# A change to a kernel

A Trainium2 kernel in raw Bass. Each change is traced through the code before it is run; then its result is given, and at the end why.

## The inputs

From the reference program:

~~~python
kernel_name = 'mk_xattn_ffn_d1_seqx_r4_d2e700'
~~~

The reference program's inputs, by name, type and shape:

~~~text
x: float32 [4, 512, 256]
ctx_1024: float32 [4, 64, 256]
L0_xattn_Wq: float32 [256, 256]
L0_xattn_bq: float32 [256]
L0_xattn_Wk: float32 [256, 256]
L0_xattn_bk: float32 [256]
L0_xattn_Wv: float32 [256, 256]
L0_xattn_bv: float32 [256]
L0_xattn_We: float32 [256, 256]
L0_xattn_be: float32 [256]
L0_ffn_router_w: float32 [256, 8]
L0_ffn_router_b: float32 [8]
L0_ffn_expert_up: float32 [8, 1024, 256]
L0_ffn_expert_down: float32 [8, 256, 1024]
~~~

## The kernel

This version passes the check below. Parts that the changes do not touch are left out, as marked.

~~~python
from contextlib import ExitStack
import concourse.bass as bass
from concourse import mybir
from concourse.alu_op_type import AluOpType as ALU
F32 = mybir.dt.float32
F32R = mybir.dt.float32r
BF16 = mybir.dt.bfloat16
I32 = mybir.dt.int32
U32 = mybir.dt.uint32
ACT = mybir.ActivationFunctionType
AX_X = mybir.AxisListType.X
P = 128
B, L, D = 4, 512, 256
S, H, HE = 64, 16, 16
NE, FF, TOPK = 8, 1024, 2
T = B * L
LT = L // P
NTOK = T // P
# ... lines 19 to 35 stand in the diff
NCONST = _at
EARLY = CONST["sel"][0]
def constants():
    import numpy as np
    c = np.zeros((P, NCONST), np.float32)
    p = np.arange(P)
    def part(name):
        a, b = CONST[name]
        return c[:, a:b]
# ... lines 45 to 51 left out
    for r in range(32):
        for j in range(8):
            sel[r, j] = (r % H) == 2 * j + p // S
        head = 8 * (r // 2 % 2) + 2 * (r // 4 % 4) + r % 2
        for k in range(KD):
            feat[r, k] = head == 8 * k + p // HE
# ... lines 58 to 67 stand in the diff
    part("expert")[:] = np.arange(NE)
    return c
def build(nc, x, ctx_t, ctx_t2, wq, wk, wv, we, bqk, bv, be, router_w, router_b, up, down, const, out, rows):
    with ExitStack() as ctx:
        def sb(name, shape, dt=F32):
            return ctx.enter_context(nc.sbuf_tensor(name, shape, dt))
        def ps(name, shape, dt=F32):
            return ctx.enter_context(nc.psum_tensor(name, shape, dt))
        def sem(name):
            return ctx.enter_context(nc.semaphore(name))
        cst = sb("cst", [P, NCONST])
        def c(name):
            a, b = CONST[name]
            return cst[:, a:b]
        sel_r = sb("sel_r", [P, 8, P], F32R)
        feat_r = sb("feat_r", [P, KD, P], F32R)
        zero_r = sb("zero_r", [P, P], F32R)
# ... lines 85 to 96 left out
        kT_h, kT_l = sb("kT_h", [P, KD, B * S]), sb("kT_l", [P, KD, B * S])
        v_all = sb("v_all", [P, B, D])
        xall = sb("xall", [P, NTOK, D])
        stat1 = sb("stat1", [P, NTOK, 6])
        mv1 = sb("mv1", [P, NTOK, 2])
        var1 = sb("var1", [P, NTOK])
# ... lines 103 to 110 stand in the diff
        nmxT = sb("nmxT", [P, L], F32R)
        prob = sb("prob", [P, 4, L])
        wraw = prob
        av = sb("av", [P, KD, L])
        den = sb("den", [P, L])
# ... lines 116 to 123 left out
        xr = sb("xr", [P, LT, XROW])
        x2T = sb("x2T", [P, LT, KD, P])
# ... lines 126 to 137 left out
        pk = sb("pk", [P, TOPK, LT, NE])
        rank = sb("rank", [P, TOPK * LT])
        cmp = sb("cmp", [P, TOPK * LT, COLS - 1])
        ltile, lrow, key, val = (sb(n, [P, TOPK * LT]) for n in ("ltile", "lrow", "key", "val"))
# ... lines 142 to 191 stand in the diff
            sem(n) for n in "v_nmh v_nml v_rden v_rdh v_rdl v_att v_at v_x1".split())
        v_stat2, v_var2, v_xn2, v_lg, v_pr, v_top, v_mk, v_msum = (
# ... lines 194 to 213 stand in the diff
            x_t = x.rearrange("(t p) d -> p t d", p=P)
            sp.dma_start(xall[:, 0:LT, :], x_t[:, 0:LT, :]).then_inc(d_x0, 16)
            sp.dma_start(cst[:, 0:EARLY], const[:, 0:EARLY]).then_inc(d_const, 16)
# ... lines 217 to 224 left out
            sp.dma_start(xall[:, LT:NTOK, :], x_t[:, LT:NTOK, :]).then_inc(d_x, 16)
            sp.dma_start(raw_w(2), rows_of(wv)).then_inc(d_v, 16)
            sp.dma_start(ctxT2[:, :, :, :].rearrange("p k b s -> p k (b s)"), rows_of(ctx_t2)).then_inc(d_v, 16)
            sp.dma_start(raw_w(3), rows_of(we)).then_inc(d_we, 16)
            sp.dma_start(cst[:, EARLY:NCONST], const[:, EARLY:NCONST]).then_inc(d_sel, 16)
            sp.wait_ge(g_rw, 1)
            sp.dma_start(rw[:, :, 0:NE], rows_of(router_w)).then_inc(d_w, 16)
# ... lines 232 to 243 stand in the diff
                sp.dma_start(raw01[:, 0, :], up[bass.ds(i, 1)].rearrange("a p n -> (a p) n")).then_inc(d_raw01, 16)
                sp.dma_start(raw01[:, 1, :], down[bass.ds(i, 1)].rearrange("a p n -> (a p) n")).then_inc(d_raw01, 16)
            def store(g):
                sp.wait_ge(v_x1, 2 * g + 2)
                sp.dma_start(out[bass.ds(g * L, L), :].rearrange("(t p) d -> p t d", p=P),
                             xall[:, bass.ds(g * LT, LT), :]).then_inc(d_x1, 16)
                sp.wait_ge(v_comb, g + 1)
                sp.dma_start(rows[bass.ds(g * L, L), :].rearrange("(t p) d -> p t d", p=P),
                             xr[:, :, :]).then_inc(d_rows, 16)
            load01(0)
            with sp.Fori(1, B) as i:
                load01(i)
                store(i - 1)
            store(B - 1)
# ... lines 258 to 264 stand in the diff
                    .then_inc(d_rawd, 16)
        @block.gpsimd
        def _(pool):
            g = nc.gpsimd
            g.memset(rw[:, :, :], 0.0).then_inc(g_rw, 1)
            g.memset(prime[:, 3:4], 0.0).then_inc(g_zero, 1)
# ... lines 271 to 276 stand in the diff
                pool.wait_ge(a_at, KD * b + 2)
                g.tensor_tensor(at_l[:, 1, :], av[:, 1, :], at_h[:, 1, :].bitcast(F32), ALU.subtract)\
                    .then_inc(g_at, 1)
# ... lines 280 to 323 left out
            pool.wait_ge(g_zero, 4)
            key_blocks(0)
            pool.wait_ge(d_w, 64)
            residual(0)
            value_blocks(0)
# ... lines 329 to 336 stand in the diff
                att_low(i - 1)
                halves_rstd2(i - 1)
                value_blocks(i)
                low01(i)
# ... lines 341 to 391 stand in the diff
            def attention_constants():
                act.wait_ge(d_const, 16)
                a.activation(upper_bf[:, :], c("upper"), ACT.Identity).then_inc(a_const, 1)
                a.activation(ones_bf[:, :], c("ones"), ACT.Identity).then_inc(a_const, 1)
                act.wait_ge(d_sel, 16)
# ... lines 397 to 502 left out
            rden_turn(B - 1)
            att_high(B - 1)
# ... lines 505 to 564 stand in the diff
            v.memset(seen[:, :], 0.0).then_inc(v_seen, 1)
            v.memset(seen_bf[:, :], 0.0).then_inc(v_seen, 1)
            def settle(n):
                v.memset(prime[:, n:n + 1], 0.0)
# ... lines 569 to 810 left out
            dve.wait_ge(p_fin, 1)
            v.tensor_scalar(slot[:, 0:NE * COLS], bankM[:, 0:NE * COLS], c("spare"), None, ALU.add)\
                .then_inc(v_slot, 1)
            v.tensor_scalar(slot[:, NE * COLS:MAPC], c("iota")[:, 0:32], 0.0, c("spare"), ALU.mult, ALU.add)\
                .then_inc(v_slot, 1)
            dve.wait_ge(v_done, 1)
# ... lines 817 to 926 stand in the diff
            ident = c("ident")
            def three(out_, left_h, left_l, right_h, right_l, first, last):
                mm(out_, left_h, right_h, start=first, stop=False)
                mm(out_, left_h, right_l, start=False, stop=False)
                return mm(out_, left_l, right_h, start=False, stop=last)
            def keys():
                pe.wait_ge(d_k, 48)
                for k in range(KD):
                    for d in range(KD):
                        last = mm(bankC[:, k, 0:B * S], wraw[:, 1, d * D + k * P:d * D + (k + 1) * P], ctxT[:, d, :],
                                  start=(d == 0), stop=(d == KD - 1))
                    last.then_inc(p_kv, 1)
            def values_of_two(n):
                pe.wait_ge(d_v, 32)
                for h in range(2):
                    for d in range(KD):
                        last = mm(bankA[:, n, h * D:(h + 1) * D], ctxT2[:, d, 2 * n + h, :],
                                  wraw[:, 2, d * D:(d + 1) * D], start=(d == 0), stop=(d == KD - 1))
                last.then_inc(p_kv, 1)
            def x_turn(b, n):
                if not (isinstance(b, int) and b == 0 and n == 0):
                    pe.wait_ge(v_xT, 2 * b + n)
                for t in range(2):
                    pe.wait_ge(v_xn, LT * b + 2 * n + t + 1)
                    for k in range(KD):
                        o = (t * KD + k) * P
                        last = nc.tensor.transpose(bankB1[:, o:o + P], xn[:, 2 * n + t, k * P:(k + 1) * P], ident)
                last.then_inc(p_xT, 1)
            def project_q(b):
# ... lines 956 to 958 left out
                for k in (1, 0):
# ... lines 960 to 962 left out
                    for d in range(KD):
                        last = three(bankB[k][:, :], wq_h[:, d, o], wq_l[:, d, o], xnT_h[:, d, :], xnT_l[:, d, :],
# ... lines 965 to 978 left out
            def max_turn(b):
                pe.wait_ge(v_nml, b + 1)
                for t in range(LT):
                    last = nc.tensor.transpose(bankC[:, 2, t * P:(t + 1) * P], nmx[:, t, :], ident)
# ... lines 983 to 1007 left out
            def den_turn(b):
                pe.wait_ge(a_den, b + 1)
                pe.wait_ge(a_av, KD * b + 1)
                for t in range(LT):
                    last = nc.tensor.transpose(bankA[:, 0, t * P:(t + 1) * P], den[:, t * P:(t + 1) * P], ident)
# ... lines 1013 to 1045 left out
            def logits(b):
                pe.wait_ge(v_x1, 2 * b + 2)
                for k in range(KD):
                    for t in range(LT):
                        pe.wait_ge(a_x2T, 2 * b + t // 2 + 1)
                        last = mm(bankB0[32 * t:32 * t + 32, 0:P], rw[:, k, :], x2T[:, t, k, :],
# ... lines 1052 to 1056 left out
            def positions(b, counts):
# ... lines 1058 to 1061 left out
                if last_batch:
                    everyone = counts[:, LT * NE:(LT + 1) * NE]
                    mm(everyone, ones_bf[:, :], seen_bf[:, :], start=True, stop=False, skip_group_check=True)
                    for t in range(LT):
                        mm(everyone, ones_bf[:, :], msum_bf[:, t, :], start=False, stop=(t == LT - 1),
                           skip_group_check=True)
# ... lines 1068 to 1074 left out
            def slots(b, half):
                for q in range(4 * half, 4 * half + 4):
                    pe.wait_ge(v_hot, 8 * b + q + 1)
                    pe.wait_ge(v_put, 8 * b + q + 1)
                    mm(bankM[:, 0:P], hot[:, q % 4, :], put[:, q % 4, :], start=False, stop=False,
                       skip_group_check=True).then_inc(p_map, 1)
# ... lines 1081 to 1138 left out
            pe.wait_ge(v_done, 1)
            slots(B - 1, 0)
# ... lines 1141 to 1215 stand in the diff
    from concourse.bass_utils import run_bass_kernel_spmd
    a = {k: np.asarray(v_) for k, v_ in inputs.items()}
    ctx_ = a["ctx_1024"]
    up = a["L0_ffn_expert_up"].transpose(0, 2, 1).reshape(2 * NE, P, FF)
    down = a["L0_ffn_expert_down"].transpose(0, 2, 1).reshape(NE, 2, 4, P, D).transpose(0, 1, 3, 2, 4)
# ... lines 1221 to 1237 left out
    rows = nc.dram_tensor("rows", (T + P, XROW), F32, kind="Internal").ap()
# ... lines 1239 to 1241 left out
~~~

## The check

Each version is built for the chip and then run in the instruction-level simulator with its race detector on. The run must end, and the outputs must be finite and agree with the reference within bounds. A version can fail by a data race, a semaphore race, a deadlock, NaN or inf, wrong values, a read of memory that it has not written, or a refusal by the build. The simulator fills memory that was never written with NaN and refuses most reads of bytes that still belong to an earlier tile.

## Change 1, to the kernel above

~~~diff
--- before.py
+++ after.py
@@ -19,17 +19,18 @@
 KD = D // P
 KF = FF // P
 MINT = 2
-NT = T * TOPK // P + MINT * (NE - TOPK)
-NTAB = NT + 3
 EPS = 1e-5
 SCALE = HE ** -0.5
 XROW = D + NE
 COLS = NTOK
 MAPC = NE * COLS + 32
+SPARE = NE * COLS
+UNITS = COLS // 2
+W2 = 2 * P
 _at = 0
 CONST = {}
 for _name, _n in (("ident", P), ("iota", P), ("upper", P), ("ones", P), ("head", 8), ("densel", 2 * 32),
-                  ("tile", 1), ("tile2", 1), ("step", COLS - 1), ("flip", NE), ("token", NTOK), ("spare", 1),
+                  ("step", COLS - 1), ("token", NTOK), ("spare", 1),
                   ("power", 16), ("expert", NE), ("sel", 8 * P), ("feat", KD * P)):
     CONST[_name] = (_at, _at + _n)
     _at += _n
@@ -58,10 +59,7 @@
     for k in range(2):
         for h in range(2):
             part("densel").reshape(P, 2, 32)[h * S:(h + 1) * S, k, 2 * k + h] = 1
-    part("tile")[:] = p[:, None]
-    part("tile2")[:] = p[:, None] - 2
     part("step")[:] = P * np.arange(1, COLS)
-    part("flip")[:] = [0] + [1 if e % 2 else -1 for e in range(1, NE)]
     part("token")[:] = P * np.arange(NTOK) + p[:, None] - T
     part("spare")[:] = T + p[:, None]
     part("power")[:] = -0.5
@@ -103,8 +101,9 @@
         rstd1 = sb("rstd1", [P, NTOK])
         xn = sb("xn", [P, LT, D])
         xnT_h, xnT_l = sb("xnT_h", [P, KD, L], F32R), sb("xnT_l", [P, KD, L], F32R)
-        q_h, q_l = sb("q_h", [P, KD, L], F32R), sb("q_l", [P, KD, L], F32R)
-        kbd_h, kbd_l = sb("kbd_h", [P, KD, 8, S], F32R), sb("kbd_l", [P, KD, 8, S], F32R)
+        qk_h, qk_l = sb("qk_h", [P, 2, KD, L], F32R), sb("qk_l", [P, 2, KD, L], F32R)
+        q_h, q_l = qk_h[:, 0, :, :], qk_l[:, 0, :, :]
+        kbd_h, kbd_l = (part[:, 1, :, :].rearrange("p k (h s) -> p k h s", h=8) for part in (qk_h, qk_l))
         vbd = sb("vbd", [P, 8, 32])
         nmax = sb("nmax", [P, LT, H])
         nmx = sb("nmx", [P, LT, P])
@@ -142,50 +141,40 @@
         hot = sb("hot", [P, 4, P], F32R)
         put = sb("put", [P, 4, P], F32R)
         slot = sb("slot", [P, MAPC], I32)
-        ntile, tend, tbeg = (sb(n, [P, NE]) for n in ("ntile", "tend", "tbeg"))
+        ntile, nunit, uend = (sb(n, [P, NE]) for n in ("ntile", "nunit", "uend"))
         big = sb("big", [P, NE, COLS - 1])
-        on = sb("on", [P, NE])
-        onb = sb("onb", [P, NE])
-        onf = sb("onf", [P, NE])
-        onf2 = sb("onf2", [P, NE])
-        te1, tb, tone, tsec, tlt, par2, tsp, traw, pair = (
-            sb(n, [P, 1]) for n in ("te1", "tb", "tone", "tsec", "tlt", "par2", "tsp", "traw", "pair"))
-        pack = sb("pack", [P, 8])
-        tab = sb("tab", [8, NTAB], I32)
-        w_i, tcol_i, split_i, te_i, tpar_i = (tab[i:i + 1, :] for i in range(5))
-        nt_i = tab[5:6, 0:1]
+        tab = sb("tab", [1, 2 * NE + 1], I32)
         raw01 = sb("raw01", [P, 2, 1024])
         up_w = sb("up_w", [P, 2, 2, KD, FF], F32R)
         dn_w = sb("dn_w", [P, 2, KF, 2, D], F32R)
         idx_g = sb("idx_g", [P, 2], I32)
-        idx_s = sb("idx_s", [P, 1], I32)
-        gate = sb("gate", [P, NTAB])
+        idx_s = sb("idx_s", [P, 2], I32)
+        gate = sb("gate", [P, 2, 2, NE])
         prime = sb("prime", [P, 14])
+        spot = sb("spot", [1, 10])
         raw = xall[:, :, :].rearrange("p t d -> p (t d)")
-        hbuf = raw01[:, 0, :]
-        y = x2T[:, 0, :, :].rearrange("p k l -> p (k l)")
-        osb = x2T[:, 1, :, :].rearrange("p k l -> p (k l)")
-        xT_h, xT_l = xnT_h[:, 0, 0:D], xnT_l[:, 0, 0:D]
-        hT_h = q_h[:, :, :].rearrange("p k l -> p (k l)")
-        hT_l = q_l[:, :, :].rearrange("p k l -> p (k l)")
+        hbuf = raw01[:, :, :].rearrange("p a n -> p (a n)")
+        y = x2T[:, 0:2, :, :].rearrange("p t k l -> p t (k l)")
+        xT_h, xT_l = xnT_h[:, 0, :], xnT_l[:, 0, :]
+        hT_h, hT_l = (part[:, :, :, :].rearrange("p a k l -> p (a k l)") for part in (qk_h, qk_l))
         bankM = ps("bankM", [P, 512])
         bankA = ps("bankA", [P, 2, 512])
         bankB0 = ps("bankB0", [P, 512])
         bankB1 = ps("bankB1", [P, 512])
         bankC = ps("bankC", [P, 3, 512])
         bankB = [bankB0, bankB1]
-        d_const, d_sel, d_x0, d_x, d_zero = (sem(n) for n in ("d_const", "d_sel", "d_x0", "d_x", "d_zero"))
+        d_const, d_sel, d_x0, d_x = (sem(n) for n in ("d_const", "d_sel", "d_x0", "d_x"))
         d_k, d_q, d_v, d_we, d_w = (sem(n) for n in ("d_k", "d_q", "d_v", "d_we", "d_w"))
         d_x1, d_rows = sem("d_x1"), sem("d_rows")
         d_raw01, d_rawu, d_rawd = sem("d_raw01"), sem("d_rawu"), sem("d_rawd")
-        d_gather = [sem("d_gather0"), sem("d_gather1")]
+        d_gather = sem("d_gather")
         d_add = sem("d_add")
         a_const, a_wsplit, a_k, a_v, a_xT, a_q, a_nmT, a_exp = (
             sem(n) for n in "a_const a_wsplit a_k a_v a_xT a_q a_nmT a_exp".split())
         a_av, a_den, a_rdT, a_at, a_x2T, a_ex, a_lgT, a_w01 = (
             sem(n) for n in "a_av a_den a_rdT a_at a_x2T a_ex a_lgT a_w01".split())
-        a_fxT, a_fhT, a_gelu, a_osb, a_whi = (
-            sem(n) for n in "a_fxT a_fhT a_gelu a_osb a_whi".split())
+        a_fxT, a_gelu, a_y, a_whi = (
+            sem(n) for n in "a_fxT a_gelu a_y a_whi".split())
         v_wsplit, v_k, v_stat1, v_var1, v_xn, v_xT, v_q, v_max = (
             sem(n) for n in "v_wsplit v_k v_stat1 v_var1 v_xn v_xT v_q v_max".split())
         v_nmh, v_nml, v_rden, v_rdh, v_rdl, v_att, v_at, v_x1 = (
@@ -194,20 +183,36 @@
             sem(n) for n in "v_stat2 v_var2 v_xn2 v_lg v_pr v_top v_mk v_msum".split())
         v_seen, v_comb, v_mbf, v_mtot, v_pos, v_key, v_hot, v_put = (
             sem(n) for n in "v_seen v_comb v_mbf v_mtot v_pos v_key v_hot v_put".split())
-        v_pack, v_tab, v_slot, v_done, v_fxT, v_gate, v_fhT, v_y = (
-            sem(n) for n in "v_pack v_tab v_slot v_done v_fxT v_gate v_fhT v_y".split())
-        v_wlo, = (
-            sem(n) for n in "v_wlo".split())
+        v_tab, v_slot, v_done, v_fxT, v_gate, v_fhh, v_fhT, v_y0, v_si, v_wlo = (
+            sem(n) for n in "v_tab v_slot v_done v_fxT v_gate v_fhh v_fhT v_y0 v_si v_wlo".split())
         g_zero, g_kbd, g_vbd, g_rstd1, g_res, g_rstd2, g_rw, g_w01 = (
             sem(n) for n in "g_zero g_kbd g_vbd g_rstd1 g_res g_rstd2 g_rw g_w01".split())
-        g_gi, g_si, g_at, g_vb = (
-            sem(n) for n in "g_gi g_si g_at g_vb".split())
+        g_gi, g_at, g_vb = (
+            sem(n) for n in "g_gi g_at g_vb".split())
         p_kv, p_xT, p_q, p_s, p_nmT, p_sT, p_av, p_denT = (
             sem(n) for n in "p_kv p_xT p_q p_s p_nmT p_sT p_av p_denT".split())
         p_rdT, p_bc, p_proj, p_x2T, p_lg, p_pos, p_map, p_lgT = (
             sem(n) for n in "p_rdT p_bc p_proj p_x2T p_lg p_pos p_map p_lgT".split())
-        p_fin, p_tab, p_fxT, p_fhT, p_up, p_dn = (
-            sem(n) for n in "p_fin p_tab p_fxT p_fhT p_up p_dn".split())
+        p_fin, p_fxT, p_up, p_dn = (
+            sem(n) for n in "p_fin p_fxT p_up p_dn".split())
+        def tiles_of(eng, e):
+            return eng.value_load(tab[0:1, bass.ds(e, 1)], min_val=MINT, max_val=COLS)
+        def units_before(eng, e):
+            return 0 if isinstance(e, int) and e == 0 else \
+                eng.value_load(tab[0:1, bass.ds(NE + e, 1)], min_val=1, max_val=NE * UNITS)
+        def every_expert(eng, expert):
+            expert(0, 0, None)
+            with eng.Fori(0, NE // 2 - 1) as i:
+                expert(2 * i + 1, 1, 0)
+                expert(2 * i + 2, 0, 1)
+            expert(NE - 1, 1, None)
+        def later_units(eng, tiles, pair, single):
+            with eng.Fori(1, UNITS) as u:
+                with eng.If(tiles > 2 * u):
+                    with eng.If(tiles > 2 * u + 1):
+                        pair(u)
+                    with eng.Else():
+                        single(u)
         block = ctx.enter_context(nc.Block())
         @block.sync
         def _(sp):
@@ -232,12 +237,6 @@
             sp.dma_start(bv_b[:, :], bv.rearrange("(a n) -> a n", a=1).broadcast_to([P, D])).then_inc(d_w, 16)
             sp.dma_start(be_b[:, :], be.rearrange("(a n) -> a n", a=1).broadcast_to([P, D])).then_inc(d_w, 16)
             sp.dma_start(rb[:, :], router_b.rearrange("(a n) -> a n", a=1).broadcast_to([P, NE])).then_inc(d_w, 16)
-            sp.wait_ge(g_zero, 2)
-            zeros = zero_r[:, :].bitcast(F32)
-            zeros_d = zeros.rearrange("p (a n) -> p a n", a=1).broadcast_to([P, KD, P])
-            sp.dma_start(rows[T:T + P, 0:D].rearrange("p (a n) -> p a n", a=KD), zeros_d).then_inc(d_zero, 16)
-            sp.dma_start(rows[T:T + P, D:XROW], zeros[:, 0:NE]).then_inc(d_zero, 16)
-            sp.dma_start(out[T:T + P, :].rearrange("p (a n) -> p a n", a=KD), zeros_d).then_inc(d_zero, 16)
             def load01(i):
                 if not (isinstance(i, int) and i == 0):
                     sp.wait_ge(g_w01, 2 * i)
@@ -258,7 +257,7 @@
             sp.wait_ge(d_x1, 16 * B)
             for e in range(2, NE):
                 if e > 2:
-                    sp.wait_ge(v_wlo, 8 + 4 * (e - 2))
+                    sp.wait_ge(v_wlo, 16 + 8 * (e - 2))
                 sp.dma_start(raw[:, 0:2048].rearrange("p (h n) -> p h n", h=2), up[2 * e:2 * e + 2].rearrange("h p n -> p h n"))\
                     .then_inc(d_rawu, 16)
                 sp.dma_start(raw[:, 2048:4096].rearrange("p (h n) -> p h n", h=2), down[2 * e:2 * e + 2].rearrange("h p n -> p h n"))\
@@ -271,6 +270,12 @@
             g.memset(zero_r[:, :].bitcast(F32), 0.0).then_inc(g_zero, 1)
             g.memset(nmx[:, :, :], 0.0).then_inc(g_zero, 1)
             g.memset(rdm[:, :, :], 0.0).then_inc(g_zero, 1)
+            pool.wait_ge(g_zero, 2)
+            zeros = zero_r[:, :].bitcast(F32)
+            zeros_d = zeros.rearrange("p (a n) -> p a n", a=1).broadcast_to([P, KD, P])
+            g.dma_start(rows[T:T + P, 0:D].rearrange("p (a n) -> p a n", a=KD), zeros_d).then_inc(d_add, 16)
+            g.dma_start(rows[T:T + P, D:XROW], zeros[:, 0:NE]).then_inc(d_add, 16)
+            g.dma_start(out[T:T + P, :].rearrange("p (a n) -> p a n", a=KD), zeros_d).then_inc(d_add, 16)
             def rstd(out_, var_, n):
                 return g.tensor_tensor(out_, var_, c("power")[:, 0:n], ALU.pow)
             def att_low(b):
@@ -329,8 +334,8 @@
             pool.wait_ge(v_var1, 2)
             rstd(rstd1[:, LT:NTOK], var1[:, LT:NTOK], NTOK - LT).then_inc(g_rstd1, 1)
             low01(0)
-            def settle():
-                g.tensor_tensor(prime[0:1, 2:3], prime[0:1, 3:4], prime[0:1, 3:4], ALU.add)
+            def settle(n):
+                g.tensor_tensor(spot[0:1, n:n + 1], prime[0:1, 3:4], prime[0:1, 3:4], ALU.add)
             with pool.Fori(1, B) as i:
                 key_blocks(i)
                 residual(i)
@@ -341,51 +346,52 @@
             halves_rstd2(B - 1)
             pool.wait_ge(v_slot, 2)
             pool.wait_ge(d_rows, 16 * B)
-            pool.wait_ge(d_zero, 48)
+            pool.wait_ge(d_add, 48)
             pool.wait_ge(d_x1, 16 * B)
-            def gather(t, ring, nth, col=None):
-                if col is None:
-                    col = pool.value_load(tcol_i[:, bass.ds(t, 1)], min_val=0, max_val=MAPC - 1)
-                if not (isinstance(t, int) and t < 2):
-                    pool.wait_ge(d_gather[ring], 16 * nth)
-                g.tensor_copy(idx_g[:, ring:ring + 1], slot[:, bass.ds(col, 1)]).then_inc(g_gi, 1)
-                pool.wait_ge(g_gi, t + 1)
-                if not (isinstance(t, int) and t < 2):
-                    pool.wait_ge(p_fxT, t - 1)
-                    pool.wait_ge(v_gate, t - 1)
-                settle()
-                g.indirect_dma_start(xr[:, ring, :], None, rows, bass.IndirectOffsetOnAxis(idx_g[:, ring:ring + 1], 0),
-                                     bounds_check=T + P - 1).then_inc(d_gather[ring], 16)
-            def add(t):
-                col = pool.value_load(tcol_i[:, bass.ds(t, 1)], min_val=0, max_val=MAPC - 1)
-                if not (isinstance(t, int) and t == 0):
-                    pool.wait_ge(d_add, 16 * t)
-                g.tensor_copy(idx_s[:, :], slot[:, bass.ds(col, 1)]).then_inc(g_si, 1)
-                pool.wait_ge(g_si, t + 1)
-                pool.wait_ge(v_y, t + 1)
-                settle()
-                g.indirect_dma_start(out, bass.IndirectOffsetOnAxis(idx_s[:, 0:1], 0), y, None,
+            def address(n, col):
+                if not (isinstance(n, int) and n == 0):
+                    pool.wait_ge(d_gather, 32 * n)
+                    settle(2)
+                g.tensor_copy(idx_g[:, :], slot[:, bass.ds(col, 2)]).then_inc(g_gi, 1)
+            def gather(n, t):
+                if t == 0:
+                    pool.wait_ge(g_gi, n + 1)
+                    if not (isinstance(n, int) and n == 0):
+                        pool.wait_ge(p_fxT, n)
+                        pool.wait_ge(v_gate, n)
+                    settle(4)
+                g.indirect_dma_start(xr[:, t, :], None, rows, bass.IndirectOffsetOnAxis(idx_g[:, t:t + 1], 0),
+                                     bounds_check=T + P - 1).then_inc(d_gather, 16)
+            def add(n, t, mark=8):
+                if t == 0:
+                    pool.wait_ge(v_si, n)
+                pool.wait_ge(d_add, 32 * n + 16 + 16 * t)
+                pool.wait_ge(a_y, 2 * n + 1 + t)
+                settle(mark + t)
+                g.indirect_dma_start(out, bass.IndirectOffsetOnAxis(idx_s[:, t:t + 1], 0), y[:, t, :], None,
                                      bounds_check=T + P - 1, compute_op=ALU.add).then_inc(d_add, 16)
-            gather(0, 0, 0, col=0)
-            gather(1, 1, 0, col=1)
+            def gather_and_add(n, col):
+                address(n, col)
+                for t in range(2):
+                    gather(n, t)
+                    add(n, t)
+            address(0, 0)
+            gather(0, 0)
+            gather(0, 1)
             pool.wait_ge(v_tab, 1)
-            nt = pool.value_load(nt_i, min_val=MINT * NE, max_val=NT)
-            gather(2, 0, 1)
-            gather(3, 1, 1)
-            add(0)
-            with pool.Fori(1, NT // 2) as u:
-                t = 2 * u
-                with pool.If(nt > t):
-                    gather(t + 2, 0, u + 1)
-                    add(t - 1)
-                    with pool.If(nt > t + 1):
-                        gather(t + 3, 1, u + 1)
-                        add(t)
-                        with pool.If(nt < t + 3):
-                            add(t + 1)
-                    with pool.Else():
-                        add(t)
-            pool.wait_ge(d_add, 16 * nt)
+            def expert(e, buf, prep):
+                tiles, before = tiles_of(pool, e), units_before(pool, e)
+                def unit(u):
+                    gather_and_add(before + u, e * COLS + 2 * u)
+                if not (isinstance(e, int) and e == 0):
+                    unit(0)
+                later_units(pool, tiles, unit, unit)
+            every_expert(pool, expert)
+            units = units_before(pool, NE)
+            gather_and_add(units, SPARE)
+            for t in range(2):
+                add(units + 1, t, 6)
+            pool.wait_ge(d_add, 32 * units + 80)
         @block.scalar
         def _(act):
             a = nc.scalar
@@ -505,60 +511,61 @@
             x2_turn(B - 1)
             logit_copy(B - 1)
             router_exp(B - 1)
-            a.activation(prime[:, 0:1], c("ones")[:, 0:1], ACT.Gelu).then_inc(a_whi, 8)
-            def x_high_f(t):
-                act.wait_ge(p_fxT, t + 1)
-                a.activation(xT_h, bankA[:, 0, 0:D], ACT.Identity).then_inc(a_fxT, 1)
-            def h_high(t):
-                for n in range(2):
-                    act.wait_ge(p_fhT, 2 * t + n + 1)
-                    a.activation(hT_h[:, n * 512:(n + 1) * 512], bankB[n][:, :], ACT.Identity).then_inc(a_fhT, 1)
-            def gelu(t, n):
-                act.wait_ge(p_up, 2 * t + n + 1)
-                a.activation(hbuf[:, n * 512:(n + 1) * 512], bankC[:, n, :], ACT.Gelu).then_inc(a_gelu, 1)
-            def low_part(t):
-                act.wait_ge(p_dn, t + 1)
-                act.wait_ge(v_gate, t + 1)
-                a.activation(osb, bankC[:, 2, D:2 * D], ACT.Identity, scale=gate[:, bass.ds(t, 1)]).then_inc(a_osb, 1)
-            def weights_high(sp_e, other, nraw, half):
-                with act.If(sp_e > 1):
-                    act.wait_ge(d_rawd if half else d_rawu, 16 * nraw)
-                    for n in range(2):
-                        if half:
-                            a.activation(dn_w[:, bass.ds(other, 1), 4 * n:4 * n + 4, 0, :].rearrange("p a c n -> p (a c) n"),
-                                 raw[:, 2048 + n * 1024:2048 + (n + 1) * 1024].rearrange("p (c n) -> p c n", c=4), ACT.Identity)\
-                                     .then_inc(a_whi, 1)
-                        else:
-                            a.activation(up_w[:, 0, bass.ds(other, 1), n, :], raw[:, n * FF:(n + 1) * FF], ACT.Identity)\
-                                .then_inc(a_whi, 1)
+            act.wait_ge(v_y0, 1)
+            a.activation(prime[:, 0:1], c("ones")[:, 0:1], ACT.Gelu).then_inc(a_y, 4)
+            def x_high_f(n):
+                act.wait_ge(p_fxT, n + 1)
+                a.activation(xT_h, bankA[:, 0, :], ACT.Identity).then_inc(a_fxT, 1)
+            def weights_high(e, buf, pieces):
+                for q in pieces:
+                    act.wait_ge(d_rawd if q >= 4 else d_rawu, 16 * (e - 1))
+                    src = raw[:, q * 512:(q + 1) * 512]
+                    if q >= 4:
+                        a.activation(dn_w[:, buf, 2 * q - 8:2 * q - 6, 0, :], src.rearrange("p (c n) -> p c n", c=2),
+                                     ACT.Identity).then_inc(a_whi, 1)
+                    else:
+                        a.activation(up_w[:, 0, buf, q // 2, (q % 2) * 512:(q % 2 + 1) * 512], src, ACT.Identity)\
+                            .then_inc(a_whi, 1)
+            def gelu(n, b, inc):
+                act.wait_ge(p_up, 4 * n + inc * (b + 1))
+                a.activation(hbuf[:, b * 512:(b + 1) * 512], bankC[:, b % 3, :], ACT.Gelu).then_inc(a_gelu, inc)
             x_high_f(0)
-            gelu(0, 0)
-            x_high_f(1)
-            gelu(0, 1)
-            h_high(0)
             act.wait_ge(v_tab, 1)
-            nt = act.value_load(nt_i, min_val=MINT * NE, max_val=NT)
-            def tile(t):
-                gelu(t, 0)
-                x_high_f(t + 1)
-                gelu(t, 1)
-                split = act.value_load(split_i[:, bass.ds(t, 1)], min_val=2, max_val=127)
-                sp_e, other, nraw = split // 16, 1 - split % 2, split // 2 % 8
-                weights_high(sp_e, other, nraw, 0)
-                low_part(t - 1)
-                h_high(t)
-                weights_high(sp_e, other, nraw, 1)
-            tile(1)
-            with act.Fori(1, NT // 2) as u:
-                t = 2 * u
-                with act.If(nt > t):
-                    tile(t)
-                    with act.If(nt > t + 1):
-                        tile(t + 1)
-                        with act.If(nt < t + 3):
-                            low_part(t + 1)
-                    with act.Else():
-                        low_part(t)
+            def expert(e, buf, prep):
+                tiles, before = tiles_of(act, e), units_before(act, e)
+                def gate_of(n, t):
+                    return gate_flat[:, bass.ds((n % 2) * 2 * NE + t * NE + e, 1)]
+                def result(n, t, inc):
+                    act.wait_ge(p_dn, 2 * n + t + inc)
+                    act.wait_ge(v_gate, n + 1)
+                    act.wait_ge(d_add, 32 * n + 80)
+                    a.activation(y[:, t, :], bankB[t][:, 0:D], ACT.Identity, scale=gate_of(n, t))\
+                        .then_inc(a_y, inc)
+                def pair(u, ahead=None):
+                    n = before + u
+                    gelu(n, 0, 1)
+                    gelu(n, 1, 1)
+                    if ahead is not None:
+                        weights_high(e + 1, ahead, (0,))
+                    gelu(n, 2, 1)
+                    if ahead is not None:
+                        weights_high(e + 1, ahead, (1,))
+                    gelu(n, 3, 1)
+                    x_high_f(n + 1)
+                    if ahead is not None:
+                        weights_high(e + 1, ahead, range(2, 8))
+                    result(n, 0, 1)
+                    result(n, 1, 1)
+                def single(u):
+                    n = before + u
+                    gelu(n, 0, 2)
+                    gelu(n, 1, 2)
+                    x_high_f(n + 1)
+                    result(n, 0, 2)
+                pair(0, prep)
+                later_units(act, tiles, pair, single)
+            gate_flat = gate[:, :, :, :].rearrange("p r t e -> p (r t e)")
+            every_expert(act, expert)
         @block.vector
         def _(dve):
             v = nc.vector
@@ -817,110 +824,79 @@
             v.tensor_reduce(ntile[:, :], big[:, :, :], AX_X, ALU.add).then_inc(v_done, 1)
             dve.wait_ge(v_done, 2)
             v.tensor_scalar(ntile[:, :], ntile[:, :], 1.0, float(MINT), ALU.add, ALU.max).then_inc(v_done, 1)
-            dve.wait_ge(v_done, 3)
-            v.tensor_tensor_scan(tend[:, :], c("ones")[:, 0:NE], ntile[:, :], 0.0, ALU.mult, ALU.add)\
+            v.tensor_reduce(nunit[:, :], big[:, :, 1:COLS - 1:2], AX_X, ALU.add).then_inc(v_done, 1)
+            dve.wait_ge(v_done, 4)
+            v.tensor_scalar(nunit[:, :], nunit[:, :], 1.0, None, ALU.add).then_inc(v_done, 1)
+            dve.wait_ge(v_done, 5)
+            v.tensor_tensor_scan(uend[:, :], c("ones")[:, 0:NE], nunit[:, :], 0.0, ALU.mult, ALU.add)\
                 .then_inc(v_done, 1)
-            dve.wait_ge(v_done, 4)
-            v.tensor_tensor(tbeg[:, :], tend[:, :], ntile[:, :], ALU.subtract).then_inc(v_done, 1)
-            dve.wait_ge(v_done, 5)
-            v.tensor_scalar(on[:, :], tbeg[:, :], c("tile"), None, ALU.is_le).then_inc(v_done, 1)
-            v.scalar_tensor_tensor(out=onb[:, :], in0=tbeg[:, :], scalar=c("tile"), in1=tbeg[:, :],
-                                   op0=ALU.is_le, op1=ALU.mult).then_inc(v_done, 1)
-            v.scalar_tensor_tensor(out=onf[:, :], in0=tbeg[:, :], scalar=c("tile"), in1=c("flip"),
-                                   op0=ALU.is_le, op1=ALU.mult).then_inc(v_done, 1)
-            v.scalar_tensor_tensor(out=onf2[:, :], in0=tbeg[:, :], scalar=c("tile2"), in1=c("flip"),
-                                   op0=ALU.is_le, op1=ALU.mult).then_inc(v_done, 1)
-            v.tensor_copy(pack[:, 5:8], tend[:, NE - 1:NE].broadcast_to([P, 3])).then_inc(v_done, 1)
-            dve.wait_ge(v_done, 9)
-            v.tensor_reduce(te1[:, :], on[:, :], AX_X, ALU.add).then_inc(v_done, 1)
-            v.tensor_reduce(tb[:, :], onb[:, :], AX_X, ALU.max).then_inc(v_done, 1)
-            v.tensor_reduce(pack[:, 4:5], onf[:, :], AX_X, ALU.add).then_inc(v_done, 1)
-            v.tensor_reduce(par2[:, :], onf2[:, :], AX_X, ALU.add).then_inc(v_done, 1)
-            dve.wait_ge(v_done, 12)
-            v.tensor_scalar(tone[:, :], tb[:, :], -1.0, c("tile"), ALU.mult, ALU.add).then_inc(v_done, 1)
-            v.tensor_scalar(tlt[:, :], te1[:, :], float(NE) - 0.5, None, ALU.is_lt).then_inc(v_done, 1)
-            v.tensor_scalar(pack[:, 3:4], te1[:, :], -1.0, None, ALU.add).then_inc(v_done, 1)
-            dve.wait_ge(v_done, 16)
-            v.tensor_scalar(tsec[:, :], tone[:, :], 1.0, tlt[:, :], ALU.is_equal, ALU.mult).then_inc(v_done, 1)
-            v.scalar_tensor_tensor(out=pair[:, :], in0=pack[:, 4:5], scalar=2.0, in1=par2[:, :],
-                                   op0=ALU.mult, op1=ALU.add).then_inc(v_done, 1)
-            dve.wait_ge(v_done, 17)
-            v.scalar_tensor_tensor(out=pack[:, 1:2], in0=pack[:, 3:4], scalar=float(COLS), in1=tone[:, :],
-                                   op0=ALU.mult, op1=ALU.add).then_inc(v_done, 1)
-            dve.wait_ge(v_done, 18)
-            v.tensor_tensor(tsp[:, :], te1[:, :], tsec[:, :], ALU.mult).then_inc(v_done, 1)
-            dve.wait_ge(v_done, 19)
-            v.scalar_tensor_tensor(out=pack[:, 0:1], in0=pack[:, 3:4], scalar=4.0, in1=pair[:, :],
-                                   op0=ALU.mult, op1=ALU.add).then_inc(v_done, 1)
-            dve.wait_ge(v_done, 21)
-            v.tensor_scalar(traw[:, :], tsp[:, :], -1.0, 1.0, ALU.add, ALU.max).then_inc(v_done, 1)
-            v.scalar_tensor_tensor(out=tsp[:, :], in0=tsp[:, :], scalar=16.0, in1=pack[:, 4:5],
-                                   op0=ALU.mult, op1=ALU.add).then_inc(v_done, 1)
-            dve.wait_ge(v_done, 24)
-            v.scalar_tensor_tensor(out=pack[:, 2:3], in0=traw[:, :], scalar=2.0, in1=tsp[:, :],
-                                   op0=ALU.mult, op1=ALU.add).then_inc(v_pack, 1)
-            dve.wait_ge(p_tab, 1)
-            v.tensor_copy(tab[:, :], bankA[0:8, 1, 0:NTAB]).then_inc(v_tab, 1)
-            def x_low_f(t, ring, nth):
-                e = 0 if isinstance(t, int) and t < MINT else dve.value_load(te_i[:, bass.ds(t, 1)], min_val=0, max_val=NE - 1)
-                dve.wait_ge(d_gather[ring], 16 * (nth + 1))
-                v.tensor_copy(gate[:, bass.ds(t, 1)], xr[:, ring, bass.ds(D + e, 1)]).then_inc(v_gate, 1)
-                dve.wait_ge(a_fxT, t + 1)
-                v.tensor_tensor(xT_l, bankA[:, 0, 0:D], xT_h.bitcast(F32), ALU.subtract).then_inc(v_fxT, 1)
-            def h_low(t):
-                for n in range(2):
-                    dve.wait_ge(a_fhT, 2 * t + n + 1)
-                    o = slice(n * 512, (n + 1) * 512)
-                    v.tensor_tensor(hT_l[:, o], bankB[n][:, :], hT_h[:, o].bitcast(F32), ALU.subtract)\
-                        .then_inc(v_fhT, 1)
-            def result(t):
-                dve.wait_ge(a_osb, t + 1)
-                if not (isinstance(t, int) and t == 0):
-                    dve.wait_ge(d_add, 16 * t)
-                v.scalar_tensor_tensor(out=y, in0=bankC[:, 2, 0:D], scalar=gate[:, bass.ds(t, 1)],
-                                           in1=osb, op0=ALU.mult, op1=ALU.add).then_inc(v_y, 1)
-            def weights_low(e, other, half):
-                with dve.If(e > 1):
-                    for n in range(2):
-                        dve.wait_ge(a_whi, 4 * e + 2 * half + n + 1)
-                        settle(10 + 2 * half + n)
-                        if half:
-                            dst = dn_w[:, bass.ds(other, 1), 4 * n:4 * n + 4, :, :].rearrange("p a c h n -> p (a c) h n")
-                            v.tensor_tensor(dst[:, :, 1, :],
-                                                raw[:, 2048 + n * 1024:2048 + (n + 1) * 1024]
-                                                .rearrange("p (c n) -> p c n", c=4),
-                                                dst[:, :, 0, :].bitcast(F32), ALU.subtract).then_inc(v_wlo, 1)
-                        else:
-                            v.tensor_tensor(up_w[:, 1, bass.ds(other, 1), n, :].rearrange("p a n -> p (a n)"),
-                                                raw[:, n * FF:(n + 1) * FF],
-                                                up_w[:, 0, bass.ds(other, 1), n, :].bitcast(F32)
-                                                .rearrange("p a n -> p (a n)"), ALU.subtract).then_inc(v_wlo, 1)
+            v.tensor_copy(tab[0:1, 0:NE], ntile[0:1, :]).then_inc(v_done, 1)
+            dve.wait_ge(v_done, 7)
+            v.tensor_copy(tab[0:1, NE + 1:2 * NE + 1], uend[0:1, :]).then_inc(v_tab, 1)
+            v.memset(y[:, :, :], 0.0).then_inc(v_y0, 1)
+            v.tensor_copy(idx_s[:, :], slot[:, SPARE:SPARE + 2]).then_inc(v_si, 1)
+            def x_low_f(n):
+                first = isinstance(n, int) and n == 0
+                dve.wait_ge(a_fxT, n + 1)
+                v.tensor_tensor(xT_l, bankA[:, 0, :], xT_h.bitcast(F32), ALU.subtract).then_inc(v_fxT, 1)
+                dve.wait_ge(d_gather, 32 * (n + 1))
+                if not first:
+                    dve.wait_ge(a_y, 2 * n + 2)
+                v.tensor_copy(gate_slot(n), xr[:, 0:2, D:XROW]).then_inc(v_gate, 1)
+            def gate_slot(n):
+                if isinstance(n, int):
+                    return gate[:, n % 2, :, :]
+                return gate[:, bass.ds(n % 2, 1), :, :].rearrange("p r t e -> p (r t) e")
+            def h_split(n, b, inc):
+                o = slice(b * 512, (b + 1) * 512)
+                dve.wait_ge(a_gelu, 4 * n + inc * (b + 1))
+                v.tensor_copy(hT_h[:, o], hbuf[:, o]).then_inc(v_fhh, inc)
+                dve.wait_ge(v_fhh, 4 * n + inc * (b + 1))
+                v.tensor_tensor(hT_l[:, o], hbuf[:, o], hT_h[:, o].bitcast(F32), ALU.subtract).then_inc(v_fhT, inc)
+            def weights_low(e, buf, pieces):
+                for q in pieces:
+                    dve.wait_ge(a_whi, 8 * (e - 2) + q + 1)
+                    src = raw[:, q * 512:(q + 1) * 512]
+                    if q >= 4:
+                        part = dn_w[:, buf, 2 * q - 8:2 * q - 6, :, :]
+                        v.tensor_tensor(part[:, :, 1, :], src.rearrange("p (c n) -> p c n", c=2),
+                                        part[:, :, 0, :].bitcast(F32), ALU.subtract).then_inc(v_wlo, 1)
+                    else:
+                        o = slice((q % 2) * 512, (q % 2 + 1) * 512)
+                        v.tensor_tensor(up_w[:, 1, buf, q // 2, o], src, up_w[:, 0, buf, q // 2, o].bitcast(F32),
+                                        ALU.subtract).then_inc(v_wlo, 1)
             dve.wait_ge(g_w01, 8)
-            v.memset(prime[:, 1:2], 0.0).then_inc(v_wlo, 8)
-            x_low_f(0, 0, 0)
-            x_low_f(1, 1, 0)
-            h_low(0)
+            v.memset(prime[:, 1:2], 0.0).then_inc(v_wlo, 16)
+            x_low_f(0)
             dve.wait_ge(v_tab, 1)
-            nt = dve.value_load(nt_i, min_val=MINT * NE, max_val=NT)
-            def tile(t, ring, nth):
-                x_low_f(t + 1, ring, nth)
-                split = dve.value_load(split_i[:, bass.ds(t, 1)], min_val=2, max_val=127)
-                sp_e, other = split // 16, 1 - split % 2
-                weights_low(sp_e, other, 0)
-                result(t - 1)
-                h_low(t)
-                weights_low(sp_e, other, 1)
-            tile(1, 0, 1)
-            with dve.Fori(1, NT // 2) as u:
-                t = 2 * u
-                with dve.If(nt > t):
-                    tile(t, 1, u)
-                    with dve.If(nt > t + 1):
-                        tile(t + 1, 0, u + 1)
-                        with dve.If(nt < t + 3):
-                            result(t + 1)
-                    with dve.Else():
-                        result(t)
+            def expert(e, buf, prep):
+                tiles, before = tiles_of(dve, e), units_before(dve, e)
+                def address(n, u):
+                    dve.wait_ge(d_add, 32 * n + 80)
+                    v.tensor_copy(idx_s[:, :], slot[:, bass.ds(e * COLS + 2 * u, 2)]).then_inc(v_si, 1)
+                def pair(u, ahead=None):
+                    n = before + u
+                    h_split(n, 0, 1)
+                    h_split(n, 1, 1)
+                    if ahead is not None:
+                        weights_low(e + 1, ahead, (0,))
+                    h_split(n, 2, 1)
+                    if ahead is not None:
+                        weights_low(e + 1, ahead, (1,))
+                    h_split(n, 3, 1)
+                    x_low_f(n + 1)
+                    if ahead is not None:
+                        weights_low(e + 1, ahead, range(2, 8))
+                    address(n, u)
+                def single(u):
+                    n = before + u
+                    h_split(n, 0, 2)
+                    h_split(n, 1, 2)
+                    x_low_f(n + 1)
+                    address(n, u)
+                pair(0, prep)
+                later_units(dve, tiles, pair, single)
+            every_expert(dve, expert)
         @block.tensor
         def _(pe):
             mm = nc.tensor.matmul
@@ -1141,75 +1117,66 @@
             slots(B - 1, 1)
             mm(bankM[:, 0:P], zero_r[:, :], zero_r[:, :], start=False, stop=True, skip_group_check=True)\
                 .then_inc(p_fin, 1)
-            def x_turn_f(t, ring, nth):
-                pe.wait_ge(d_gather[ring], 16 * (nth + 1))
+            def x_turn_f(n):
+                pe.wait_ge(d_gather, 32 * (n + 1))
                 for k in range(KD):
-                    last = nc.tensor.transpose(bankA[:, 0, k * P:(k + 1) * P], xr[:, ring, k * P:(k + 1) * P], ident)
+                    for t in range(2):
+                        o = k * W2 + t * P
+                        last = nc.tensor.transpose(bankA[:, 0, o:o + P], xr[:, t, k * P:(k + 1) * P], ident)
                 last.then_inc(p_fxT, 1)
-            def h_turn(t):
-                for n in range(2):
-                    pe.wait_ge(a_gelu, 2 * t + n + 1)
-                    for m in range(4):
-                        o = (4 * n + m) * P
-                        last = nc.tensor.transpose(bankB[n][:, m * P:(m + 1) * P], hbuf[:, o:o + P], ident)
-                    last.then_inc(p_fhT, 1)
-            def up_product(t, par):
-                pe.wait_ge(v_fxT, t + 1)
-                for n in range(2):
-                    o = slice(n * 512, (n + 1) * 512)
-                    for k in range(KD):
-                        x_o = slice(k * P, (k + 1) * P)
-                        last = three(bankC[:, n, :], xT_h[:, x_o], xT_l[:, x_o],
-                                     up_w[:, 0, bass.ds(par, 1), k, o].rearrange("p a n -> p (a n)"),
-                                     up_w[:, 1, bass.ds(par, 1), k, o].rearrange("p a n -> p (a n)"),
-                                     k == 0, k == KD - 1)
-                    last.then_inc(p_up, 1)
-            def down_product(t, par):
-                for m in range(KF):
-                    if m % 4 == 0:
-                        pe.wait_ge(v_fhT, 2 * t + m // 4 + 1)
-                    o = slice(m * P, (m + 1) * P)
-                    wd = dn_w[:, bass.ds(par, 1), m, :, :].rearrange("p a h n -> p (a h n)")
-                    mm(bankC[:, 2, :], hT_h[:, o], wd, start=(m == 0), stop=False)
-                    last = mm(bankC[:, 2, 0:D], hT_l[:, o], wd[:, 0:D], start=False, stop=(m == KF - 1))
-                last.then_inc(p_dn, 1)
-            pe.wait_ge(v_pack, 1)
-            nc.tensor.transpose(bankA[0:8, 1, 0:NTAB], pack[0:NTAB, :], ident[0:NTAB, 0:NTAB]).then_inc(p_tab, 1)
-            pe.wait_ge(v_wlo, 8)
-            x_turn_f(0, 0, 0)
-            up_product(0, 0)
-            x_turn_f(1, 1, 0)
-            h_turn(0)
-            up_product(1, 0)
+            def up_product(buf, m, out_, width):
+                for k in range(KD):
+                    o = slice(k * W2, k * W2 + width)
+                    w = slice(m * P, (m + 1) * P)
+                    last = three(out_, up_w[:, 0, buf, k, w], up_w[:, 1, buf, k, w], xT_h[:, o], xT_l[:, o],
+                                 k == 0, k == KD - 1)
+                return last
+            def down_product(buf, m, t, width):
+                h = slice(m * width + t * P, m * width + (t + 1) * P)
+                out_ = bankB[t][:, 0:D]
+                mm(out_, hT_h[:, h], dn_w[:, buf, m, 0, :], start=(m == 0), stop=False)
+                mm(out_, hT_h[:, h], dn_w[:, buf, m, 1, :], start=False, stop=False)
+                return mm(out_, hT_l[:, h], dn_w[:, buf, m, 0, :], start=False, stop=(m == KF - 1))
+            x_turn_f(0)
             pe.wait_ge(v_tab, 1)
-            nt = pe.value_load(nt_i, min_val=MINT * NE, max_val=NT)
-            def tile(t, ring, nth):
-                word = pe.value_load(w_i[:, bass.ds(t + 1, 1)], min_val=0, max_val=4 * NE - 1)
-                x_turn_f(t + 1, ring, nth)
-                down_product(t - 1, word % 2)
-                h_turn(t)
-                return word
-            def next_up(t, word):
-                pe.wait_ge(v_wlo, 4 * (word // 4) + 4)
-                up_product(t, word // 2 % 2)
-            def last_down(t):
-                par = pe.value_load(tpar_i[:, bass.ds(t, 1)], min_val=0, max_val=1)
-                down_product(t, par)
-            word = tile(1, 0, 1)
-            next_up(2, word)
-            with pe.Fori(1, NT // 2) as u:
-                t = 2 * u
-                with pe.If(nt > t):
-                    word = tile(t, 1, u)
-                    with pe.If(nt > t + 1):
-                        next_up(t + 1, word)
-                        word = tile(t + 1, 0, u + 1)
-                        with pe.If(nt > t + 2):
-                            next_up(t + 2, word)
-                        with pe.Else():
-                            last_down(t + 1)
-                    with pe.Else():
-                        last_down(t)
+            def expert(e, buf, prep):
+                tiles, before = tiles_of(pe, e), units_before(pe, e)
+                pe.wait_ge(v_wlo, 8 * e + 8)
+                def pair(u):
+                    n = before + u
+                    pe.wait_ge(v_fxT, n + 1)
+                    for m in range(KF):
+                        if m == 6:
+                            pe.wait_ge(a_gelu, 4 * n + 1)
+                        last = up_product(buf, m, bankC[:, m // 2 % 3, (m % 2) * W2:(m % 2 + 1) * W2], W2)
+                        if m % 2:
+                            last.then_inc(p_up, 1)
+                    x_turn_f(n + 1)
+                    pe.wait_ge(a_y, 2 * n + 4)
+                    for m in range(KF):
+                        if m % 2 == 0:
+                            pe.wait_ge(v_fhT, 4 * n + m // 2 + 1)
+                        for t in range(2):
+                            last = down_product(buf, m, t, W2)
+                            if m == KF - 1:
+                                last.then_inc(p_dn, 1)
+                def single(u):
+                    n = before + u
+                    pe.wait_ge(v_fxT, n + 1)
+                    for m in range(KF):
+                        last = up_product(buf, m, bankC[:, m // 4, (m % 4) * P:(m % 4 + 1) * P], P)
+                        if m % 4 == 3:
+                            last.then_inc(p_up, 2)
+                    x_turn_f(n + 1)
+                    pe.wait_ge(a_y, 2 * n + 4)
+                    for m in range(KF):
+                        if m % 4 == 0:
+                            pe.wait_ge(v_fhT, 4 * n + m // 2 + 2)
+                        last = down_product(buf, m, 0, P)
+                    last.then_inc(p_dn, 2)
+                pair(0)
+                later_units(pe, tiles, pair, single)
+            every_expert(pe, expert)
 def kernel(**inputs):
     import numpy as np
     import concourse.bacc as bacc
~~~

### Trace

1. Hunks in order.
- Constants: `NT`, `NTAB`, `tile`, `tile2`, `flip` go; `SPARE`=128, `UNITS`=8, `W2`=256 come.
- `q_*` and `kbd_*` become halves of `qk_h`/`qk_l`.
- New `nunit`, `uend`, `tab[1,17]`, `idx_s[P,2]`, `gate[P,2,2,8]`, `spot`. `hbuf` is all of `raw01`, `y` is `x2T[:,0:2]`, `hT` spans `qk` (2048 columns).
- Semaphores: one `d_gather`; new `a_y`, `v_fhh`, `v_y0`, `v_si`; loop helpers over experts and units.
- The zero DMAs move from SP (`d_zero`) to Pool (`d_add`); SP's `v_wlo` wait becomes 16+8(e-2).
- Pool: `settle(n)`, `address`, `gather`, `add`.
- ACT, DVE, PE: `pair`/`single` units over `bankA[:,0]`, `bankC`, `bankB0/1`.

2. The table. `v_done` is taken as 1 at `wait_ge(v_done, 1)` (its producer is left out). The reduce gives 2, `ntile` 3, the `nunit` reduce 4, +1 gives 5, the scan 6, the `ntile` copy 7. `wait_ge(v_done, 7)` precedes the `v_tab` copy, so `v_tab` covers both halves. `big[:, :, 1:15:2]` picks steps 256…1792, so `nunit` = ceil(tiles/2), floor 1, which matches `later_units` (tiles 5: u=1 pair, u=2 single, 3 units). Is unwritten `tab[0,8]` read? `units_before` returns 0 for the literal e=0; all other calls have e≥1, up to index 16. Never read.

3. `d_add`. Three zero DMAs follow `wait_ge(g_zero, 2)` and give 48; only the full 48 is awaited. The first add is n=1: t=0 waits 48, t=1 waits 64, end 80. It needs `v_si`≥1 (the `SPARE` copy) and `a_y`≥3, 4, given by the +4 after `wait_ge(v_y0, 1)`, so zeros go to spare rows. `add(n)` carries unit n-2: `add(2,0)` waits `v_si` 2 (`address(0)`) and `a_y` 5 (`result(0,0)`). `result(n)` and DVE `address(n)` wait 32n+80, the end of `add(n+1,1)`, before rewriting `y` and `idx_s`. Can `add(n+2,0)` fill that count early? It needs `a_y` 2n+5 and `v_si` n+2, both behind those waits. With U units adds run 1…U+1: 48+32(U+1)=32U+80, the final wait. The two accumulating DMAs are serial.

4. `single` rewrites only `y[:,0]`, yet `add(n+2,1)` scatters `y[:,1]`. Its index is column e·16+2u+1, an unused tile; `slot` is `bankM` plus `spare`, so an empty entry is T+p. That stale, finite data lands in rows T…T+127, one row per partition, within `bounds_check`. How `bankM` starts at zero is left out and unchanged.

5. `d_gather` with two DMAs in flight. The Trainium skill, "DMA: Bandwidth & Descriptors", warns that a shared semaphore can be filled by a later DMA. All waits are multiples of 32. `gather(n+1)` needs `p_fxT` n+1 and `v_gate` n+1, raised only after PE and DVE passed 32(n+1); these also free `xr`. `idx_g` is rewritten after `d_gather` 32n and read after `g_gi` n+1. No partial count can meet a wait.

6. Cycle test, unit n. PE `x_turn_f(n+1)` needs both gathers n+1; between them sits `add(n+1,0)`, needing `result(n-1,0)` and `address(n-1)`. Those need `p_dn` of n-1, `x_low_f(n)` and `add(n)`, all earlier. `x_low_f(n+1)` waits `a_y` 2n+4 = `result(n-1)` done. On the last unit `gather_and_add(units, SPARE)` supplies gather U. Every dependence points backwards.

7. PSUM. In `pair`, m=0…7 writes `bankC` banks 0,0,1,1,2,2,0,0. The return to bank 0 has `wait_ge(a_gelu, 4 * n + 1)`. The Trainium skill, "PSUM — Partial Sum Buffer", says a start flag clears the bank's bits but not data; the even-m group is complete before the odd-m start, so its sums stay. The next unit's m=0 follows the `v_fhT` 4n+4 wait, which lies behind all gelus (in `single`, m=4 waits 4n+4). `bankB[t]` is rewritten after `a_y` 2n+4; `result(n,0)` reads `bankB0` while PE writes `bankB1`. `bankA[:,0]` is read by ACT, then DVE after `a_fxT`, and rewritten after `v_fxT` n+1. The dropped `v_pack` wait leaves `x_turn_f(0)` behind `d_gather` 32, which follows `v_slot` 2 and `p_fin`; the earlier readers of `bankA` are left out.

8. Layout. The transpose offset `k*W2 + t*P` matches `slice(k*W2, k*W2+width)`. Pair output m sits at `hbuf` column 512(m//2)+256(m%2)=256m, single at 128m; both equal `m*width + t*P`. The gate index 16(n%2)+8t+e matches `gate_slot`. Slot n%2 is rewritten after `a_y` 2n+2 = `result(n-2)`, and read after `v_gate` n+1. Indices agree.

9. `hbuf`, `hT`. `gelu(n,b)` waits `p_up`, raised after unit n-1's down products; the Trainium skill, "TensorE: Matmul & The Clock Gate", states that matmuls finish in program order. That orders the rewrites of `hbuf` and `hT`. The DVE read of its own `hT_h` has `wait_ge(v_fhh, …)`. For unit 0, `g_w01` 8 → `v_wlo` 16 → PE's wait frees `raw01`. DVE already writes F32R in `hT_l`; the copy adds an SBUF-to-SBUF 4-byte operand pair.

10. Weights. Expert 1 prepares 2 into buffer 0, … expert 6 prepares 7 into buffer 1. The first write follows `gelu(n,1)`, hence all matmuls of expert e-1. `a_whi` now starts at 0: e=2 waits 1…8, e=7 waits 41…48. `v_wlo` goes 16, 24, …, 64; PE waits 8, 16, 24, …, 64; SP waits 24 before reloading `raw` for e=3. `d_rawu` 16(e-1) gives 16 for e=2 and 96 for e=7. Piece q=4 maps to chunks 0:2, q=7 to 6:8. The counts meet exactly.

11. Same-engine neighbours. The copy of `slot[:, SPARE:SPARE+2]` has no `v_slot` wait, but `wait_ge(v_done, 2)` through 7 are raised by later instructions of the same FIFO queue. On Pool, each repeat of `settle(2/4/8/9)` has a `g_gi` increment and wait between; the tail, which has none, uses marks 6 and 7. The `y` memset follows `p_fin`, after the `logits` reads of `x2T`.

12. Build. SBUF growth is a few words, PSUM stays at 8 banks, and there are fewer semaphores. Register use of the nested `Fori`/`If` cannot be counted from the printed lines.

13. Forecast. No step leads to a certain fault. The riskiest new access is the rewrite of `y` and `idx_s` beside the accumulating scatter, closed by `wait_ge(d_add, 32 * n + 80)`. The residual risks are the `slot` read in step 11 and a build refusal over registers. The version should pass.

Verdict before the run: it passes the check (chance of passing: 77 in 100).

### Result

The version passed the check. It also gave the right result on a Trainium2 chip.

## Why change 1 passed

A near version failed with a data race:

~~~text
RaceCondition: Single-core race (core 0)
READ(out) without proper synchronization with prior op WRITE(out) that updates d_add to 64, but this READ only waited on d_add >= 48. Both are SDMA packets (numbered per (queue, engine) ring, over the whole run, in the order their producers registered them): prior is packet #7 on SWDGE queue 0 (qPoolDynamic) engine 0; current is packet #8 on SWDGE queue 0 (qPoolDynamic) engine 0: same ring (engine 0), but no packet from #7 up to (not including) #8 carries DMB, and a bit on the later packet itself orders nothing before it. Remedy: DMB on the earlier packet (or one between them) if the producer  [cut]
[cut]
~~~

From that version to this one (the hunks that bear on the fault; 3 others are left out):

~~~diff
--- before.py
+++ after.py
@@ -349,33 +349,39 @@
             pool.wait_ge(d_add, 48)
             pool.wait_ge(d_x1, 16 * B)
-            def gather(n, col):
-                first = isinstance(n, int) and n == 0
-                if not first:
+            def address(n, col):
+                if not (isinstance(n, int) and n == 0):
                     pool.wait_ge(d_gather, 32 * n)
                     settle(2)
                 g.tensor_copy(idx_g[:, :], slot[:, bass.ds(col, 2)]).then_inc(g_gi, 1)
-                pool.wait_ge(g_gi, n + 1)
-                if not first:
-                    pool.wait_ge(p_fxT, n)
-                    pool.wait_ge(v_gate, n)
-                settle(4)
+            def gather(n, t):
+                if t == 0:
+                    pool.wait_ge(g_gi, n + 1)
+                    if not (isinstance(n, int) and n == 0):
+                        pool.wait_ge(p_fxT, n)
+                        pool.wait_ge(v_gate, n)
+                    settle(4)
+                g.indirect_dma_start(xr[:, t, :], None, rows, bass.IndirectOffsetOnAxis(idx_g[:, t:t + 1], 0),
+                                     bounds_check=T + P - 1).then_inc(d_gather, 16)
+            def add(n, t, mark=8):
+                if t == 0:
+                    pool.wait_ge(v_si, n)
+                pool.wait_ge(d_add, 32 * n + 16 + 16 * t)
+                pool.wait_ge(a_y, 2 * n + 1 + t)
+                settle(mark + t)
+                g.indirect_dma_start(out, bass.IndirectOffsetOnAxis(idx_s[:, t:t + 1], 0), y[:, t, :], None,
+                                     bounds_check=T + P - 1, compute_op=ALU.add).then_inc(d_add, 16)
+            def gather_and_add(n, col):
+                address(n, col)
                 for t in range(2):
-                    g.indirect_dma_start(xr[:, t, :], None, rows, bass.IndirectOffsetOnAxis(idx_g[:, t:t + 1], 0),
-                                         bounds_check=T + P - 1).then_inc(d_gather, 16)
-            def add(n):
-                pool.wait_ge(v_si, n)
-                pool.wait_ge(d_add, 32 * n + 16)
-                for t in range(2):
-                    pool.wait_ge(a_y, 2 * n + 1 + t)
-                    settle(8 + t)
-                    g.indirect_dma_start(out, bass.IndirectOffsetOnAxis(idx_s[:, t:t + 1], 0), y[:, t, :], None,
-                                         bounds_check=T + P - 1, compute_op=ALU.add).then_inc(d_add, 16)
+                    gather(n, t)
+                    add(n, t)
+            address(0, 0)
             gather(0, 0)
+            gather(0, 1)
             pool.wait_ge(v_tab, 1)
             def expert(e, buf, prep):
                 tiles, before = tiles_of(pool, e), units_before(pool, e)
                 def unit(u):
-                    gather(before + u, e * COLS + 2 * u)
-                    add(before + u)
+                    gather_and_add(before + u, e * COLS + 2 * u)
                 if not (isinstance(e, int) and e == 0):
                     unit(0)
~~~

The most fragile place is the pair of accumulating scatters into `out` in `add`. The rule comes from the Trainium skill, "DMA: Bandwidth & Descriptors": an accumulating DMA reads its destination and writes it later, the same queue does not order a read or a write after an earlier DMA's write, and the later one must wait for the earlier one's completion semaphore.

The near version waited once per pair, `pool.wait_ge(d_add, 32 * n + 16)`. The first add has n=1, so the wait is 48, the three zero DMAs. Its t=0 scatter raises `d_add` to 64, and t=1 was issued with only 48 seen: the two numbers in the message. The message names no source lines, but the counts 64 and 48 fit only `add(1)`, t=0 and t=1. Both use `slot[:, SPARE:SPARE + 2]`, whose two columns hold T+p, the same rows of `out`.

The same `indirect_dma_start` stands in the passing version, behind `pool.wait_ge(d_add, 32 * n + 16 + 16 * t)`: 48 for t=0, 64 for t=1, so one scatter is in flight at a time. The message offers DMB as a remedy; the skill page says barrier bits are set inside the descriptor generators and gives the author the semaphore. Whether the near version would harm real rows on a chip: not run.

The trace in hindsight. Step 3 decided it: "t=0 waits 48, t=1 waits 64", so the scatters are serial. Step 13 ranked the `y` and `idx_s` rewrite riskiest; the near run failed between the two scatters instead.

Step 12 is false in "SBUF growth is a few words": the tiles that change size, vanish or are new, with `cst` counted only by its ten dropped columns, together drop by 93 words per partition.

Steps 2, 4, 7 and 11 rested on left-out lines: the producer of `v_done` 1 and `big`, the zero start of `bankM`, earlier readers of `bankA`, the order of `logits`. The pass settles the `slot` read for the race detector and the register doubt for the build.

To carry over. When a change issues two accumulating DMAs per loop trip into one tensor, check that each waits for the full completion count of the one before it, not only for the previous trip. Run the first trip with numbers and see whether padding indices make both name the same rows.
